# A change to a kernel

A Trainium2 kernel in raw Bass. Each change is traced through the code before it is run; then its result is given, and at the end why.

## The inputs

From the reference program:

~~~python
kernel_name = 'mk_dlrm_tower_d1_rec_r8_6a1820'
~~~

The reference program's inputs, by name, type and shape:

~~~text
dense_ctx: float32 [512, 16]
ids: int32 [512, 32]
tbl_0: float32 [125000, 32]
tbl_1: float32 [12500, 32]
tbl_2: float32 [125000, 32]
tbl_3: float32 [12500, 32]
tbl_4: float32 [125000, 32]
tbl_5: float32 [1000, 32]
tbl_6: float32 [1000, 32]
tbl_7: float32 [12500, 32]
tbl_8: float32 [1250, 32]
tbl_9: float32 [125000, 32]
tbl_10: float32 [1250, 32]
tbl_11: float32 [1250, 32]
tbl_12: float32 [1250, 32]
tbl_13: float32 [1000, 32]
tbl_14: float32 [125000, 32]
tbl_15: float32 [1250, 32]
tbl_16: float32 [125000, 32]
tbl_17: float32 [125000, 32]
tbl_18: float32 [1250, 32]
tbl_19: float32 [12500, 32]
tbl_20: float32 [1000, 32]
tbl_21: float32 [1250, 32]
tbl_22: float32 [1250, 32]
tbl_23: float32 [12500, 32]
tbl_24: float32 [12500, 32]
tbl_25: float32 [1250, 32]
tbl_26: float32 [1000, 32]
tbl_27: float32 [1000, 32]
tbl_28: float32 [12500, 32]
tbl_29: float32 [1000, 32]
tbl_30: float32 [1250, 32]
tbl_31: float32 [1000, 32]
W_top1: float32 [272, 512]
b_top1: float32 [512]
W_top2: float32 [512, 256]
b_top2: float32 [256]
W_top3: float32 [256, 1]
L0_rec_filter_0: float32 [1, 1024, 128]
L0_rec_filter_1: float32 [1, 4096, 128]
~~~

## The kernel

This version passes the check below.

~~~python
from contextlib import ExitStack
import concourse.bass as bass
from concourse import mybir
FIELDS, DIM, BATCH = 32, 32, 512
MAPS = 128
QUARTERS = 128 // FIELDS
ROWS = BATCH // QUARTERS
TILES = 4
CHUNKS = ROWS // TILES
COLS = TILES * 128
RUN = TILES * DIM
SHIFTS = 4
GROUPS = 4
BANK = 512
HEADS = BANK // MAPS
BANKS = FIELDS // HEADS
HALF = BANKS // 2
FEEDS = HALF * HEADS
DRING, ARING = 4, 2
CTX, TOP1, TOP2 = 16, 512, 256
T1, T2 = TOP1 // 128, TOP2 // 128
LEAD = 3
def dlrm_tower(nc, table, ids, offsets, dense, w0a, w0b, w0c, w1, wt1, bt1, wt2, bt2, wt3, select, out):
    fp32, f32r, i32 = mybir.dt.float32, mybir.dt.float32r, mybir.dt.int32
    ALU = mybir.AluOpType
    ACT = mybir.ActivationFunctionType
    AX = mybir.AxisListType
    with ExitStack() as ctx:
        def sb(name, shape, dt=fp32):
            return ctx.enter_context(nc.sbuf_tensor(name, shape, dt))
        def sem(name):
            return ctx.enter_context(nc.semaphore(name))
        x_rows = nc.dram_tensor("x_rows", (2, FIELDS + FIELDS // 2, COLS), fp32, kind="Internal").ap()
        raw_ids = sb("raw_ids", [128, ROWS], i32)
        offset = sb("offset", [128, 1], i32)
        all_ids = sb("all_ids", [128, ROWS], i32)
        row_ids = [sb(f"row_ids{p}", [128, TILES], i32) for p in range(2)]
        emb = [sb(f"emb{p}", [128, RUN]) for p in range(2)]
        weigh = [sb(f"weigh{p}", [128, TILES, FIELDS]) for p in range(2)]
        x_same = [sb(f"x_same{p}", [128, COLS]) for p in range(2)]
        x_shift = [sb(f"x_shift{p}", [128, GROUPS, COLS]) for p in range(2)]
        x_last = [sb(f"x_last{p}", [FIELDS, COLS]) for p in range(2)]
        z = [sb(f"z{p}", [128, GROUPS, COLS]) for p in range(2)]
        z_last = [sb(f"z_last{p}", [FIELDS, COLS]) for p in range(2)]
        v = sb("v", [128, GROUPS, MAPS])
        v_b = sb("v_b", [128, GROUPS, MAPS])
        v_last = sb("v_last", [FIELDS, MAPS])
        cur1 = [sb(f"cur1_{p}", [128, COLS]) for p in range(2)]
        cur_hi = [sb(f"cur_hi{p}", [128, COLS], f32r) for p in range(2)]
        cur_lo = [sb(f"cur_lo{p}", [128, COLS], f32r) for p in range(2)]
        w_raw = sb("w_raw", [128, FIELDS * MAPS])
        w_hi = sb("w_hi", [128, FIELDS * MAPS], f32r)
        w_lo = sb("w_lo", [128, FIELDS * MAPS], f32r)
        part = [sb(f"part{p}", [128, TILES, 2, MAPS]) for p in range(2)]
        prod = [sb(f"prod{p}", [128, FEEDS, MAPS]) for p in range(2)]
        side = [sb(f"side{p}", [128, TILES, MAPS]) for p in range(2)]
        both = sb("both", [128, TILES, MAPS])
        whole = sb("whole", [128, TILES, MAPS])
        cur2 = [sb(f"cur2_{p}", [128, TILES, MAPS]) for p in range(2)]
        sel = sb("sel", [128, QUARTERS])
        pool1 = sb("pool1", [128, BATCH])
        pool2 = sb("pool2", [128, BATCH])
        ctx_sb = sb("ctx_sb", [CTX, BATCH])
        wt1_sb = sb("wt1_sb", [128, 2, TOP1])
        wt1_ctx = sb("wt1_ctx", [CTX, TOP1])
        bt1_sb = sb("bt1_sb", [128, T1])
        wt2_sb = sb("wt2_sb", [128, T1, TOP2])
        bt2_sb = sb("bt2_sb", [128, T2])
        wt3_sb = sb("wt3_sb", [128, T2])
        h1 = sb("h1", [128, T1, BATCH])
        h2 = sb("h2", [128, T2, BATCH])
        y_sb = sb("y_sb", [1, BATCH])
        def ps(name):
            return ctx.enter_context(nc.psum_tensor(name, [128, BANK], fp32))
        t_dve = [ps(f"t_dve{r}") for r in range(DRING)]
        t_act = [ps(f"t_act{r}") for r in range(ARING)]
        acc1 = ps("acc1")
        acc_pool2 = ps("acc_pool2")
        ids_loaded, v_loaded, w_loaded, top_loaded = (
            sem("ids_loaded"), sem("v_loaded"), sem("w_loaded"), sem("top_loaded"))
        gathered = [sem(f"gathered{p}") for p in range(2)]
        rows_written = [sem(f"rows_written{p}") for p in range(2)]
        x_loaded = [sem(f"x_loaded{p}") for p in range(2)]
        out_written = sem("out_written")
        ids_ready = sem("ids_ready")
        row_ids_ready = sem("row_ids_ready")
        v_ready, wh_ready, wl_ready = sem("v_ready"), sem("wh_ready"), sem("wl_ready")
        weigh_ready = sem("weigh_ready")
        z_ready = sem("z_ready")
        layer1_done = sem("layer1_done")
        hi_ready, cur1_ready = sem("hi_ready"), sem("cur1_ready")
        lo_ready = sem("lo_ready")
        pool1_ready = sem("pool1_ready")
        dve_bank, act_bank = sem("dve_bank"), sem("act_bank")
        added = sem("added")
        weighed = sem("weighed")
        folded = sem("folded")
        side_ready = sem("side_ready")
        summed = sem("summed")
        cur2_ready = sem("cur2_ready")
        pool2_done = sem("pool2_done")
        pool2_ready = sem("pool2_ready")
        top1_done, top2_done, top3_done = sem("top1_done"), sem("top2_done"), sem("top3_done")
        h1_ready, h2_ready, y_ready = sem("h1_ready"), sem("h2_ready"), sem("y_ready")
        block = ctx.enter_context(nc.Block())
        def wait(eng, s, value):
            if not (isinstance(value, int) and value <= 0):
                eng.wait_ge(s, value)
        def over_chunks(eng, chunk, head=2, tail=2):
            for c in range(head):
                chunk(c, c % 2)
            with eng.Fori(head // 2, (CHUNKS - tail) // 2) as pair:
                for parity in range(2):
                    chunk(pair * 2 + parity, parity)
            for c in range(CHUNKS - tail, CHUNKS):
                chunk(c, c % 2)
        def before(c, parity):
            return (c - parity) // 2
        LOADS = 2 + GROUPS
        @block.sync
        def _(sp):
            sp.dma_start(raw_ids[:, :], ids).then_inc(ids_loaded, 16)
            sp.dma_start(offset[:, :], offsets).then_inc(ids_loaded, 16)
            def chunk(c, p):
                turn = before(c, p) + 1
                wait(sp, layer1_done, c - 1)
                sp.wait_ge(gathered[p], turn * (16 * TILES))
                rows = x_rows[p].rearrange("h (q c) -> q h c", q=QUARTERS)
                for q in range(QUARTERS):
                    sp.dma_start(rows[q, 0:FIELDS], emb[p][q * FIELDS:(q + 1) * FIELDS, :]).then_inc(rows_written[p], 16)
                for q in range(QUARTERS):
                    sp.dma_start(rows[q, FIELDS:FIELDS + FIELDS // 2],
                                 emb[p][q * FIELDS:q * FIELDS + FIELDS // 2, :]).then_inc(rows_written[p], 16)
                sp.wait_ge(rows_written[p], turn * (16 * 2 * QUARTERS))
                src = x_rows[p]
                first, stride = src.offset, COLS
                sp.dma_start(x_same[p][:, :],
                             bass.AP(src.tensor, first, [[0, SHIFTS], [stride, FIELDS], [1, COLS]])).then_inc(x_loaded[p], 16)
                for g in range(GROUPS):
                    sp.dma_start(x_shift[p][:, g, :],
                                 bass.AP(src.tensor, first + g * SHIFTS * stride,
                                         [[stride, SHIFTS], [stride, FIELDS], [1, COLS]])).then_inc(x_loaded[p], 16)
                sp.dma_start(x_last[p][:, :], src[FIELDS // 2:FIELDS + FIELDS // 2, :]).then_inc(x_loaded[p], 16)
            over_chunks(sp, chunk)
            sp.wait_ge(y_ready, 1)
            sp.dma_start(out, y_sb[:, :]).then_inc(out_written, 16)
            sp.wait_ge(out_written, 16)
        @block.gpsimd
        def _(pool):
            def stage(c, p):
                wait(pool, rows_written[p], before(c, p) * (16 * 2 * QUARTERS))
                wait(pool, weigh_ready, c - 1)
                nc.gpsimd.tensor_copy(row_ids[p][:, :], all_ids[:, bass.ds(c * TILES, TILES)]).then_inc(row_ids_ready, 1)
            def gather(p):
                for i in range(TILES):
                    nc.gpsimd.indirect_dma_start(
                        emb[p][:, i * DIM:(i + 1) * DIM], None, table,
                        bass.IndirectOffsetOnAxis(ap=row_ids[p][:, i:i + 1], axis=0)).then_inc(gathered[p], 16)
            def fold(c, i, p, staged=None):
                src = prod[i % 2]
                tile = c * TILES + i
                pool.wait_ge(weighed, (tile + 1) * HALF)
                left, step = FEEDS // 2, 0
                while left > 1:
                    nc.gpsimd.tensor_tensor(src[:, 0:left, :], src[:, 0:left, :], src[:, left:2 * left, :],
                                            ALU.add).then_inc(folded, 1)
                    step += 1
                    pool.wait_ge(folded, tile * 3 + step)
                    left //= 2
                if i == 0:
                    wait(pool, summed, (c - 1) * 2)
                if staged is not None:
                    pool.wait_ge(row_ids_ready, staged + 1)
                nc.gpsimd.tensor_tensor(side[p][:, i, :], src[:, 0, :], src[:, 1, :], ALU.add).then_inc(side_ready, 1)
            pool.wait_ge(ids_ready, 1)
            for c in range(LEAD):
                stage(c, c % 2)
                pool.wait_ge(row_ids_ready, c + 1)
                gather(c % 2)
            def chunk(c, p):
                ahead = not (isinstance(c, int) and c + LEAD >= CHUNKS)
                for i in range(TILES):
                    if ahead and i == 1:
                        stage(c + LEAD, (p + LEAD) % 2)
                    fold(c, i, p, staged=c + LEAD if ahead and i == 1 else None)
                    if ahead and i == 1:
                        gather((p + LEAD) % 2)
            over_chunks(pool, chunk, tail=4)
        @block.scalar
        def _(act):
            act.dma_start(v[:, :, :], w0a).then_inc(v_loaded, 16)
            act.dma_start(v_b[:, :, :], w0b).then_inc(v_loaded, 16)
            act.dma_start(v_last[:, :], w0c).then_inc(v_loaded, 16)
            for k in range(4):
                part_w = slice(k * FIELDS // 4, (k + 1) * FIELDS // 4)
                act.dma_start(w_raw[:, :].rearrange("m (h n) -> m h n", n=MAPS)[:, part_w, :],
                              w1[:, part_w, :]).then_inc(w_loaded, 16)
            act.dma_start(sel[:, :], select).then_inc(top_loaded, 16)
            act.dma_start(ctx_sb[:, :], dense).then_inc(top_loaded, 16)
            act.dma_start(wt1_sb[:, :, :], wt1[0:256, :].rearrange("(k p) n -> p k n", p=128)).then_inc(top_loaded, 16)
            act.dma_start(wt1_ctx[:, :], wt1[256:256 + CTX, :]).then_inc(top_loaded, 16)
            act.dma_start(bt1_sb[:, :], bt1).then_inc(top_loaded, 16)
            act.dma_start(wt2_sb[:, :, :], wt2.rearrange("(k p) n -> p k n", p=128)).then_inc(top_loaded, 16)
            act.dma_start(bt2_sb[:, :], bt2).then_inc(top_loaded, 16)
            act.dma_start(wt3_sb[:, :], wt3).then_inc(top_loaded, 16)
            act.wait_ge(w_loaded, 64)
            nc.scalar.activation(w_hi[:, :], w_raw[:, :], ACT.Copy).then_inc(wh_ready, 1)
            def relu1(c, p):
                act.wait_ge(layer1_done, c + 1)
                wait(act, act_bank, (c - 1) * (TILES * HALF))
                nc.scalar.activation(cur_hi[p][:, :].rearrange("m (i q d) -> m i q d", i=TILES, q=QUARTERS),
                                     acc1[:, :].rearrange("m (q i d) -> m i q d", i=TILES, q=QUARTERS),
                                     ACT.Relu).then_inc(hi_ready, 1)
                wait(act, pool1_ready, c - 1)
                nc.scalar.activation(cur1[p][:, :], acc1[:, :], ACT.Relu).then_inc(cur1_ready, 1)
            def weigh_tile(c, i, p):
                tile = c * TILES + i
                wait(act, side_ready, tile - 1)
                if i == 0:
                    act.wait_ge(weigh_ready, c + 1)
                for k in range(HALF):
                    act.wait_ge(act_bank, tile * HALF + k + 1)
                    for j in range(HEADS):
                        h = HEADS * (2 * k + 1) + j
                        last = nc.scalar.activation(prod[i % 2][:, HEADS * k + j, :],
                                                    t_act[k % ARING][:, j * MAPS:(j + 1) * MAPS], ACT.Copy,
                                                    scale=weigh[p][:, i, h:h + 1])
                    last.then_inc(weighed, 1)
            def chunk(c, p):
                for i in range(TILES):
                    weigh_tile(c, i, p)
                    if i == 1 and not (isinstance(c, int) and c + 1 >= CHUNKS):
                        relu1(c + 1, 1 - p)
            relu1(0, 0)
            over_chunks(act, chunk)
            act.wait_ge(top_loaded, 16 * 8)
            for f in range(T1):
                act.wait_ge(top1_done, f + 1)
                nc.scalar.activation(h1[:, f, :], t_dve[f][:, :], ACT.Relu, bias=bt1_sb[:, f:f + 1]).then_inc(h1_ready, 1)
            for f in range(T2):
                act.wait_ge(top2_done, f + 1)
                nc.scalar.activation(h2[:, f, :], t_act[f][:, :], ACT.Relu, bias=bt2_sb[:, f:f + 1]).then_inc(h2_ready, 1)
            act.wait_ge(top3_done, 1)
            nc.scalar.activation(y_sb[:, :], acc1[0:1, :], ACT.Copy).then_inc(y_ready, 1)
        @block.vector
        def _(dve):
            dve.wait_ge(ids_loaded, 32)
            nc.vector.tensor_tensor(all_ids[:, :], raw_ids[:, :], offset[:, 0:1].to_broadcast([128, ROWS]),
                                    ALU.add).then_inc(ids_ready, 1)
            def transpose(c, p):
                dve.wait_ge(gathered[p], (before(c, p) + 1) * (16 * TILES))
                wait(dve, weighed, (c - 1) * (TILES * HALF))
                wait(dve, added, (c - 1) * (TILES * FEEDS))
                nc.vector.transpose(weigh[p][:, :, :].rearrange("p i h -> p (i h)"), emb[p][:, :]).then_inc(weigh_ready, 1)
            def products(c, p, which):
                if which == 0:
                    dve.wait_ge(x_loaded[p], (before(c, p) + 1) * (16 * LOADS))
                    wait(dve, layer1_done, c - 1)
                if which < 2:
                    g = slice(which * 2, which * 2 + 2)
                    nc.vector.tensor_tensor(z[p][:, g, :], x_shift[p][:, g, :],
                                            x_same[p][:, None, :].to_broadcast([128, 2, COLS]),
                                            ALU.mult).then_inc(z_ready, 1)
                else:
                    nc.vector.tensor_tensor(z_last[p][:, :], x_last[p][:, :], x_same[p][0:FIELDS, :],
                                            ALU.mult).then_inc(z_ready, 1)
            def lower(c, p):
                dve.wait_ge(cur1_ready, c + 1)
                wait(dve, act_bank, (c - 1) * (TILES * HALF))
                nc.vector.tensor_tensor(
                    cur_lo[p][:, :].rearrange("m (i q d) -> m i q d", i=TILES, q=QUARTERS),
                    cur1[p][:, :].rearrange("m (q i d) -> m i q d", i=TILES, q=QUARTERS),
                    cur_hi[p][:, :].bitcast(fp32).rearrange("m (i q d) -> m i q d", i=TILES, q=QUARTERS),
                    ALU.subtract).then_inc(lo_ready, 1)
            def pooling1(c, p):
                dst = pool1[:, bass.ds(c * (TILES * QUARTERS), TILES * QUARTERS)]
                nc.vector.tensor_reduce(dst.rearrange("m (i q) -> m q i", q=QUARTERS),
                                        cur1[p][:, :].rearrange("m (q i d) -> m q i d", i=TILES, q=QUARTERS),
                                        AX.X, ALU.add).then_inc(pool1_ready, 1)
            def add_tile(c, i, p):
                tile = c * TILES + i
                if i == 0:
                    wait(dve, summed, (c - 1) * 2)
                    dve.wait_ge(weigh_ready, c + 1)
                for k in range(HALF):
                    dve.wait_ge(dve_bank, tile * HALF + k + 1)
                    for j in range(HEADS):
                        h, step = HEADS * 2 * k + j, HEADS * k + j
                        src = t_dve[k % DRING][:, j * MAPS:(j + 1) * MAPS]
                        dst = part[p][:, i, step % 2, :]
                        w = weigh[p][:, i, h:h + 1]
                        if step < 2:
                            nc.vector.tensor_scalar(dst, src, w, None, ALU.mult).then_inc(added, 1)
                        else:
                            dve.wait_ge(added, tile * FEEDS + step - 1)
                            nc.vector.scalar_tensor_tensor(dst, src, w, dst, ALU.mult, ALU.add).then_inc(added, 1)
            def finish(c, p):
                dve.wait_ge(added, (c + 1) * (TILES * FEEDS))
                nc.vector.tensor_tensor(both[:, :, :], part[p][:, :, 0, :], part[p][:, :, 1, :], ALU.add).then_inc(summed, 1)
                dve.wait_ge(side_ready, (c + 1) * TILES)
                dve.wait_ge(summed, c * 2 + 1)
                nc.vector.tensor_tensor(whole[:, :, :], both[:, :, :], side[p][:, :, :], ALU.add).then_inc(summed, 1)
                dve.wait_ge(summed, c * 2 + 2)
                wait(dve, pool2_done, c - 1)
                nc.vector.tensor_scalar(cur2[p][:, :, :], whole[:, :, :], 0.0, None, ALU.max).then_inc(cur2_ready, 1)
            def pooling2(c, p):
                dve.wait_ge(pool2_done, c + 1)
                width = TILES * QUARTERS
                nc.vector.tensor_copy(pool2[:, bass.ds(c * width, width)],
                                      acc_pool2[:, 0:width]).then_inc(pool2_ready, 1)
            dve.wait_ge(v_loaded, 48)
            for s in range(1, SHIFTS):
                rows = slice(s * FIELDS, (s + 1) * FIELDS)
                nc.vector.tensor_tensor(v[rows, 0, :], v[rows, 0, :], v_b[rows, 0, :], ALU.add).then_inc(v_ready, 1)
            nc.vector.tensor_tensor(v[:, 1:GROUPS, :], v[:, 1:GROUPS, :], v_b[:, 1:GROUPS, :], ALU.add).then_inc(v_ready, 1)
            transpose(0, 0)
            for which in range(3):
                products(0, 0, which)
            dve.wait_ge(wh_ready, 1)
            nc.vector.tensor_tensor(w_lo[:, :], w_raw[:, :], w_hi[:, :].bitcast(fp32), ALU.subtract).then_inc(wl_ready, 1)
            lower(0, 0)
            pooling1(0, 0)
            for which in range(3):
                products(1, 1, which)
            def chunk(c, p):
                fixed = isinstance(c, int)
                more1, more2 = not (fixed and c + 1 >= CHUNKS), not (fixed and c + 2 >= CHUNKS)
                add_tile(c, 0, p)
                if not (fixed and c == 0):
                    finish(c - 1, 1 - p)
                add_tile(c, 1, p)
                if more1:
                    transpose(c + 1, 1 - p)
                if more2:
                    products(c + 2, p, 0)
                add_tile(c, 2, p)
                if more1:
                    lower(c + 1, 1 - p)
                    pooling1(c + 1, 1 - p)
                if not (fixed and c == 0):
                    pooling2(c - 1, 1 - p)
                add_tile(c, 3, p)
                if more2:
                    products(c + 2, p, 1)
                    products(c + 2, p, 2)
            over_chunks(dve, chunk)
            finish(CHUNKS - 1, (CHUNKS - 1) % 2)
            pooling2(CHUNKS - 1, (CHUNKS - 1) % 2)
        @block.tensor
        def _(pe):
            def layer1(c, p, groups):
                if groups[0] == 0:
                    pe.wait_ge(z_ready, c * 3 + 3)
                    wait(pe, lo_ready, c)
                    wait(pe, cur1_ready, c)
                for g in groups:
                    if g < GROUPS:
                        last = nc.tensor.matmul(acc1[:, :], v[:, g, :], z[p][:, g, :], start=g == 0, stop=False)
                    else:
                        last = nc.tensor.matmul(acc1[:, :], v_last[:, :], z_last[p][:, :], start=False, stop=True)
                if groups[-1] == GROUPS:
                    last.then_inc(layer1_done, 1)
            def layer2(c, i, p):
                tile = c * TILES + i
                cols = slice(i * 128, (i + 1) * 128)
                if i == 0:
                    pe.wait_ge(hi_ready, c + 1)
                    pe.wait_ge(lo_ready, c + 1)
                for k in range(BANKS):
                    n = tile * HALF + k // 2
                    if k % 2 == 0:
                        bank, done = t_dve[(k // 2) % DRING], dve_bank
                        wait(pe, added, (n - DRING + 1) * HEADS)
                    else:
                        bank, done = t_act[(k // 2) % ARING], act_bank
                        wait(pe, weighed, n - ARING + 1)
                    w = slice(k * BANK, (k + 1) * BANK)
                    nc.tensor.matmul(bank[:, :], cur_hi[p][:, cols], w_hi[:, w], start=True, stop=False)
                    nc.tensor.matmul(bank[:, :], cur_hi[p][:, cols], w_lo[:, w], start=False, stop=False)
                    nc.tensor.matmul(bank[:, :], cur_lo[p][:, cols], w_hi[:, w], start=False, stop=True).then_inc(done, 1)
            def pooling(c, p):
                pe.wait_ge(cur2_ready, c + 1)
                wait(pe, pool2_ready, c)
                for i in range(TILES):
                    last = nc.tensor.matmul(acc_pool2[:, i * QUARTERS:(i + 1) * QUARTERS], cur2[p][:, i, :], sel[:, :],
                                            start=True, stop=True)
                last.then_inc(pool2_done, 1)
            pe.wait_ge(v_ready, SHIFTS)
            layer1(0, 0, range(GROUPS + 1))
            pe.wait_ge(wl_ready, 1)
            pe.wait_ge(top_loaded, 16 * 8)
            def chunk(c, p):
                fixed = isinstance(c, int)
                more = not (fixed and c + 1 >= CHUNKS)
                layer2(c, 0, p)
                if more:
                    layer1(c + 1, 1 - p, range(0, 2))
                layer2(c, 1, p)
                if more:
                    layer1(c + 1, 1 - p, range(2, GROUPS + 1))
                layer2(c, 2, p)
                if not (fixed and c == 0):
                    pooling(c - 1, 1 - p)
                layer2(c, 3, p)
            over_chunks(pe, chunk)
            pooling(CHUNKS - 1, (CHUNKS - 1) % 2)
            pe.wait_ge(added, CHUNKS * TILES * FEEDS)
            pe.wait_ge(weighed, CHUNKS * TILES * HALF)
            pe.wait_ge(pool1_ready, CHUNKS)
            pe.wait_ge(pool2_ready, CHUNKS)
            for f in range(T1):
                cols = slice(f * 128, (f + 1) * 128)
                nc.tensor.matmul(t_dve[f][:, :], wt1_ctx[:, cols], ctx_sb[:, :], start=True, stop=False)
                nc.tensor.matmul(t_dve[f][:, :], wt1_sb[:, 0, cols], pool1[:, :], start=False, stop=False)
                nc.tensor.matmul(t_dve[f][:, :], wt1_sb[:, 1, cols], pool2[:, :], start=False,
                                 stop=True).then_inc(top1_done, 1)
            for f in range(T2):
                for k in range(T1):
                    if f == 0:
                        pe.wait_ge(h1_ready, k + 1)
                    last = nc.tensor.matmul(t_act[f][:, :], wt2_sb[:, k, f * 128:(f + 1) * 128], h1[:, k, :],
                                            start=k == 0, stop=k == T1 - 1)
                last.then_inc(top2_done, 1)
            for k in range(T2):
                pe.wait_ge(h2_ready, k + 1)
                last = nc.tensor.matmul(acc1[0:1, :], wt3_sb[:, k:k + 1], h2[:, k, :], start=k == 0, stop=k == T2 - 1)
            last.then_inc(top3_done, 1)
def kernel(**inputs):
    import numpy as np
    import concourse.bacc as bacc
    from concourse import mybir
    from concourse.bass_utils import run_bass_kernel_spmd
    def host(name):
        return np.asarray(inputs[name])
    tables = [host(f"tbl_{f}") for f in range(FIELDS)]
    starts = np.concatenate([[0], np.cumsum([t.shape[0] for t in tables])[:-1]]).astype(np.int32)
    shift, field = np.arange(SHIFTS * GROUPS)[:, None], np.arange(FIELDS)[None, :]
    w0 = host("L0_rec_filter_0").reshape(FIELDS, FIELDS, MAPS)
    def by_group(a):
        return a.reshape(GROUPS, SHIFTS * FIELDS, MAPS).transpose(1, 0, 2)
    arrays = {
        "table": np.concatenate(tables),
        "ids": host("ids").reshape(QUARTERS, ROWS, FIELDS).transpose(0, 2, 1).reshape(128, ROWS),
        "offsets": np.tile(starts, QUARTERS)[:, None],
        "dense": host("dense_ctx").reshape(QUARTERS, ROWS, CTX).transpose(2, 1, 0).reshape(CTX, BATCH),
        "w0a": by_group(w0[field, (field + shift) % FIELDS]),
        "w0b": by_group(w0[(field + shift) % FIELDS, field]),
        "w0c": w0[np.arange(FIELDS), (np.arange(FIELDS) + FIELDS // 2) % FIELDS],
        "w1": host("L0_rec_filter_1").reshape(FIELDS, MAPS, MAPS).transpose(1, 0, 2),
        "wt1": host("W_top1"),
        "bt1": host("b_top1").reshape(T1, 128).T,
        "wt2": host("W_top2"),
        "bt2": host("b_top2").reshape(T2, 128).T,
        "wt3": host("W_top3").reshape(T2, 128).T,
        "select": np.repeat(np.eye(QUARTERS, dtype=np.float32), DIM, axis=0),
    }
    nc = bacc.Bacc("TRN2", target_bir_lowering=False, num_devices=1)
    given, args = {}, []
    for name, a in arrays.items():
        a = np.ascontiguousarray(a)
        given[f"{name}_dram"] = a
        args.append(nc.dram_tensor(f"{name}_dram", a.shape, mybir.dt.from_np(a.dtype), kind="ExternalInput").ap())
    args.append(nc.dram_tensor("y_dram", (1, BATCH), mybir.dt.float32, kind="ExternalOutput").ap())
    dlrm_tower(nc, *args)
    result = run_bass_kernel_spmd(nc, [given], core_ids=[0])
    y = result.results[0]["y_dram"]
    return y.reshape(ROWS, QUARTERS).T.reshape(BATCH, 1)
~~~

## The check

Each version is built for the chip and then run in the instruction-level simulator with its race detector on. The run must end, and the outputs must be finite and agree with the reference within bounds. A version can fail by a data race, a semaphore race, a deadlock, NaN or inf, wrong values, a read of memory that it has not written, or a refusal by the build. The simulator fills memory that was never written with NaN and refuses most reads of bytes that still belong to an earlier tile.

## Change 1, to the kernel above

~~~diff
--- before.py
+++ after.py
@@ -17,8 +17,10 @@
 HALF = BANKS // 2
 FEEDS = HALF * HEADS
 DRING, ARING = 4, 2
+TOP_PARTS = [slice(0, BATCH - TILES * QUARTERS), slice(BATCH - TILES * QUARTERS, BATCH)]
 CTX, TOP1, TOP2 = 16, 512, 256
 T1, T2 = TOP1 // 128, TOP2 // 128
+FOLDS = [(slice(2, 9), slice(9, 16)), (slice(2, 5), slice(5, 8)), (slice(2, 4), slice(4, 9, 4))]
 LEAD = 3
 def dlrm_tower(nc, table, ids, offsets, dense, w0a, w0b, w0c, w1, wt1, bt1, wt2, bt2, wt3, select, out):
     fp32, f32r, i32 = mybir.dt.float32, mybir.dt.float32r, mybir.dt.int32
@@ -39,12 +41,14 @@
         weigh = [sb(f"weigh{p}", [128, TILES, FIELDS]) for p in range(2)]
         x_same = [sb(f"x_same{p}", [128, COLS]) for p in range(2)]
         x_shift = [sb(f"x_shift{p}", [128, GROUPS, COLS]) for p in range(2)]
-        x_last = [sb(f"x_last{p}", [FIELDS, COLS]) for p in range(2)]
+        x_last = [sb(f"x_last{p}", [3 * FIELDS, COLS]) for p in range(2)]
         z = [sb(f"z{p}", [128, GROUPS, COLS]) for p in range(2)]
-        z_last = [sb(f"z_last{p}", [FIELDS, COLS]) for p in range(2)]
+        z_last = [sb(f"z_last{p}", [3 * FIELDS, COLS]) for p in range(2)]
+        z_parts = [sb(f"z_parts{p}", [3 * FIELDS, COLS], f32r) for p in range(2)]
         v = sb("v", [128, GROUPS, MAPS])
         v_b = sb("v_b", [128, GROUPS, MAPS])
-        v_last = sb("v_last", [FIELDS, MAPS])
+        v_last = sb("v_last", [3 * FIELDS, MAPS])
+        v_parts = sb("v_parts", [3 * FIELDS, MAPS], f32r)
         cur1 = [sb(f"cur1_{p}", [128, COLS]) for p in range(2)]
         cur_hi = [sb(f"cur_hi{p}", [128, COLS], f32r) for p in range(2)]
         cur_lo = [sb(f"cur_lo{p}", [128, COLS], f32r) for p in range(2)]
@@ -76,8 +80,8 @@
         t_act = [ps(f"t_act{r}") for r in range(ARING)]
         acc1 = ps("acc1")
         acc_pool2 = ps("acc_pool2")
-        ids_loaded, v_loaded, w_loaded, top_loaded = (
-            sem("ids_loaded"), sem("v_loaded"), sem("w_loaded"), sem("top_loaded"))
+        ids_loaded, v_loaded, w_loaded, sel_loaded, top_loaded = (
+            sem("ids_loaded"), sem("v_loaded"), sem("w_loaded"), sem("sel_loaded"), sem("top_loaded"))
         gathered = [sem(f"gathered{p}") for p in range(2)]
         rows_written = [sem(f"rows_written{p}") for p in range(2)]
         x_loaded = [sem(f"x_loaded{p}") for p in range(2)]
@@ -87,6 +91,8 @@
         v_ready, wh_ready, wl_ready = sem("v_ready"), sem("wh_ready"), sem("wl_ready")
         weigh_ready = sem("weigh_ready")
         z_ready = sem("z_ready")
+        z_rounded = sem("z_rounded")
+        z_parts_ready = sem("z_parts_ready")
         layer1_done = sem("layer1_done")
         hi_ready, cur1_ready = sem("hi_ready"), sem("cur1_ready")
         lo_ready = sem("lo_ready")
@@ -106,9 +112,11 @@
         def wait(eng, s, value):
             if not (isinstance(value, int) and value <= 0):
                 eng.wait_ge(s, value)
-        def over_chunks(eng, chunk, head=2, tail=2):
+        def over_chunks(eng, chunk, head=2, tail=2, after_head=None):
             for c in range(head):
                 chunk(c, c % 2)
+            if after_head is not None:
+                after_head()
             with eng.Fori(head // 2, (CHUNKS - tail) // 2) as pair:
                 for parity in range(2):
                     chunk(pair * 2 + parity, parity)
@@ -126,12 +134,11 @@
                 wait(sp, layer1_done, c - 1)
                 sp.wait_ge(gathered[p], turn * (16 * TILES))
                 rows = x_rows[p].rearrange("h (q c) -> q h c", q=QUARTERS)
-                for q in range(QUARTERS):
-                    sp.dma_start(rows[q, 0:FIELDS], emb[p][q * FIELDS:(q + 1) * FIELDS, :]).then_inc(rows_written[p], 16)
+                sp.dma_start(rows[:, 0:FIELDS], emb[p][:, :]).then_inc(rows_written[p], 16)
                 for q in range(QUARTERS):
                     sp.dma_start(rows[q, FIELDS:FIELDS + FIELDS // 2],
                                  emb[p][q * FIELDS:q * FIELDS + FIELDS // 2, :]).then_inc(rows_written[p], 16)
-                sp.wait_ge(rows_written[p], turn * (16 * 2 * QUARTERS))
+                sp.wait_ge(rows_written[p], turn * (16 * (1 + QUARTERS)))
                 src = x_rows[p]
                 first, stride = src.offset, COLS
                 sp.dma_start(x_same[p][:, :],
@@ -140,15 +147,25 @@
                     sp.dma_start(x_shift[p][:, g, :],
                                  bass.AP(src.tensor, first + g * SHIFTS * stride,
                                          [[stride, SHIFTS], [stride, FIELDS], [1, COLS]])).then_inc(x_loaded[p], 16)
-                sp.dma_start(x_last[p][:, :], src[FIELDS // 2:FIELDS + FIELDS // 2, :]).then_inc(x_loaded[p], 16)
-            over_chunks(sp, chunk)
+                sp.dma_start(x_last[p][:, :],
+                             bass.AP(src.tensor, first + FIELDS // 2 * stride,
+                                     [[0, 3], [stride, FIELDS], [1, COLS]])).then_inc(x_loaded[p], 16)
+            def top_loads():
+                sp.dma_start(ctx_sb[:, :], dense).then_inc(top_loaded, 16)
+                sp.dma_start(wt1_sb[:, :, :], wt1[0:256, :].rearrange("(k p) n -> p k n", p=128)).then_inc(top_loaded, 16)
+                sp.dma_start(wt1_ctx[:, :], wt1[256:256 + CTX, :]).then_inc(top_loaded, 16)
+                sp.dma_start(bt1_sb[:, :], bt1).then_inc(top_loaded, 16)
+                sp.dma_start(wt2_sb[:, :, :], wt2.rearrange("(k p) n -> p k n", p=128)).then_inc(top_loaded, 16)
+                sp.dma_start(bt2_sb[:, :], bt2).then_inc(top_loaded, 16)
+                sp.dma_start(wt3_sb[:, :], wt3).then_inc(top_loaded, 16)
+            over_chunks(sp, chunk, after_head=top_loads)
             sp.wait_ge(y_ready, 1)
             sp.dma_start(out, y_sb[:, :]).then_inc(out_written, 16)
             sp.wait_ge(out_written, 16)
         @block.gpsimd
         def _(pool):
             def stage(c, p):
-                wait(pool, rows_written[p], before(c, p) * (16 * 2 * QUARTERS))
+                wait(pool, rows_written[p], before(c, p) * (16 * (1 + QUARTERS)))
                 wait(pool, weigh_ready, c - 1)
                 nc.gpsimd.tensor_copy(row_ids[p][:, :], all_ids[:, bass.ds(c * TILES, TILES)]).then_inc(row_ids_ready, 1)
             def gather(p):
@@ -156,27 +173,32 @@
                     nc.gpsimd.indirect_dma_start(
                         emb[p][:, i * DIM:(i + 1) * DIM], None, table,
                         bass.IndirectOffsetOnAxis(ap=row_ids[p][:, i:i + 1], axis=0)).then_inc(gathered[p], 16)
+            def lower_last(c, p):
+                mid = slice(FIELDS, 2 * FIELDS)
+                pool.wait_ge(z_rounded, c + 1)
+                nc.gpsimd.tensor_tensor(z_parts[p][mid, :], z_last[p][mid, :], z_parts[p][mid, :].bitcast(fp32),
+                                        ALU.subtract).then_inc(z_parts_ready, 1)
             def fold(c, i, p, staged=None):
                 src = prod[i % 2]
                 tile = c * TILES + i
                 pool.wait_ge(weighed, (tile + 1) * HALF)
-                left, step = FEEDS // 2, 0
-                while left > 1:
-                    nc.gpsimd.tensor_tensor(src[:, 0:left, :], src[:, 0:left, :], src[:, left:2 * left, :],
-                                            ALU.add).then_inc(folded, 1)
-                    step += 1
-                    pool.wait_ge(folded, tile * 3 + step)
-                    left //= 2
+                for step, (dst, other) in enumerate(FOLDS):
+                    if step > 0:
+                        pool.wait_ge(folded, tile * len(FOLDS) + step)
+                    nc.gpsimd.tensor_tensor(src[:, dst, :], src[:, dst, :], src[:, other, :], ALU.add).then_inc(folded, 1)
+                pool.wait_ge(folded, (tile + 1) * len(FOLDS))
                 if i == 0:
                     wait(pool, summed, (c - 1) * 2)
                 if staged is not None:
                     pool.wait_ge(row_ids_ready, staged + 1)
-                nc.gpsimd.tensor_tensor(side[p][:, i, :], src[:, 0, :], src[:, 1, :], ALU.add).then_inc(side_ready, 1)
+                nc.gpsimd.tensor_tensor(side[p][:, i, :], src[:, 2, :], src[:, 3, :], ALU.add).then_inc(side_ready, 1)
             pool.wait_ge(ids_ready, 1)
             for c in range(LEAD):
                 stage(c, c % 2)
                 pool.wait_ge(row_ids_ready, c + 1)
                 gather(c % 2)
+            lower_last(0, 0)
+            lower_last(1, 1)
             def chunk(c, p):
                 ahead = not (isinstance(c, int) and c + LEAD >= CHUNKS)
                 for i in range(TILES):
@@ -185,24 +207,20 @@
                     fold(c, i, p, staged=c + LEAD if ahead and i == 1 else None)
                     if ahead and i == 1:
                         gather((p + LEAD) % 2)
+                if not (isinstance(c, int) and c + 2 >= CHUNKS):
+                    lower_last(c + 2, p)
             over_chunks(pool, chunk, tail=4)
         @block.scalar
         def _(act):
             act.dma_start(v[:, :, :], w0a).then_inc(v_loaded, 16)
             act.dma_start(v_b[:, :, :], w0b).then_inc(v_loaded, 16)
-            act.dma_start(v_last[:, :], w0c).then_inc(v_loaded, 16)
+            act.dma_start(v_last[:, :], bass.AP(w0c.tensor, w0c.offset, [[0, 3], [MAPS, FIELDS], [1, MAPS]])
+                          ).then_inc(v_loaded, 16)
+            act.dma_start(sel[:, :], select).then_inc(sel_loaded, 16)
             for k in range(4):
                 part_w = slice(k * FIELDS // 4, (k + 1) * FIELDS // 4)
                 act.dma_start(w_raw[:, :].rearrange("m (h n) -> m h n", n=MAPS)[:, part_w, :],
                               w1[:, part_w, :]).then_inc(w_loaded, 16)
-            act.dma_start(sel[:, :], select).then_inc(top_loaded, 16)
-            act.dma_start(ctx_sb[:, :], dense).then_inc(top_loaded, 16)
-            act.dma_start(wt1_sb[:, :, :], wt1[0:256, :].rearrange("(k p) n -> p k n", p=128)).then_inc(top_loaded, 16)
-            act.dma_start(wt1_ctx[:, :], wt1[256:256 + CTX, :]).then_inc(top_loaded, 16)
-            act.dma_start(bt1_sb[:, :], bt1).then_inc(top_loaded, 16)
-            act.dma_start(wt2_sb[:, :, :], wt2.rearrange("(k p) n -> p k n", p=128)).then_inc(top_loaded, 16)
-            act.dma_start(bt2_sb[:, :], bt2).then_inc(top_loaded, 16)
-            act.dma_start(wt3_sb[:, :], wt3).then_inc(top_loaded, 16)
             act.wait_ge(w_loaded, 64)
             nc.scalar.activation(w_hi[:, :], w_raw[:, :], ACT.Copy).then_inc(wh_ready, 1)
             def relu1(c, p):
@@ -213,15 +231,20 @@
                                      ACT.Relu).then_inc(hi_ready, 1)
                 wait(act, pool1_ready, c - 1)
                 nc.scalar.activation(cur1[p][:, :], acc1[:, :], ACT.Relu).then_inc(cur1_ready, 1)
+            def round_last(c, p):
+                act.wait_ge(z_ready, c * 3 + 1)
+                wait(act, layer1_done, c - 1)
+                nc.scalar.activation(z_parts[p][:, :], z_last[p][:, :], ACT.Copy).then_inc(z_rounded, 1)
             def weigh_tile(c, i, p):
                 tile = c * TILES + i
                 wait(act, side_ready, tile - 1)
+                wait(act, added, (tile - 2) * FEEDS + 2)
                 if i == 0:
                     act.wait_ge(weigh_ready, c + 1)
                 for k in range(HALF):
                     act.wait_ge(act_bank, tile * HALF + k + 1)
                     for j in range(HEADS):
-                        h = HEADS * (2 * k + 1) + j
+                        h = HEADS * 2 * k + j
                         last = nc.scalar.activation(prod[i % 2][:, HEADS * k + j, :],
                                                     t_act[k % ARING][:, j * MAPS:(j + 1) * MAPS], ACT.Copy,
                                                     scale=weigh[p][:, i, h:h + 1])
@@ -231,16 +254,23 @@
                     weigh_tile(c, i, p)
                     if i == 1 and not (isinstance(c, int) and c + 1 >= CHUNKS):
                         relu1(c + 1, 1 - p)
+                    if i == 2 and not (isinstance(c, int) and c + 2 >= CHUNKS):
+                        round_last(c + 2, p)
+            round_last(0, 0)
             relu1(0, 0)
+            round_last(1, 1)
             over_chunks(act, chunk)
-            act.wait_ge(top_loaded, 16 * 8)
-            for f in range(T1):
-                act.wait_ge(top1_done, f + 1)
-                nc.scalar.activation(h1[:, f, :], t_dve[f][:, :], ACT.Relu, bias=bt1_sb[:, f:f + 1]).then_inc(h1_ready, 1)
-            for f in range(T2):
-                act.wait_ge(top2_done, f + 1)
-                nc.scalar.activation(h2[:, f, :], t_act[f][:, :], ACT.Relu, bias=bt2_sb[:, f:f + 1]).then_inc(h2_ready, 1)
-            act.wait_ge(top3_done, 1)
+            act.wait_ge(top_loaded, 16 * 7)
+            for turn, cols in enumerate(TOP_PARTS):
+                for f in range(T1):
+                    act.wait_ge(top1_done, turn * T1 + f + 1)
+                    nc.scalar.activation(h1[:, f, cols], t_dve[f][:, cols], ACT.Relu,
+                                         bias=bt1_sb[:, f:f + 1]).then_inc(h1_ready, 1)
+                for f in range(T2):
+                    act.wait_ge(top2_done, turn * T2 + f + 1)
+                    nc.scalar.activation(h2[:, f, cols], t_act[f][:, cols], ACT.Relu,
+                                         bias=bt2_sb[:, f:f + 1]).then_inc(h2_ready, 1)
+            act.wait_ge(top3_done, 2)
             nc.scalar.activation(y_sb[:, :], acc1[0:1, :], ACT.Copy).then_inc(y_ready, 1)
         @block.vector
         def _(dve):
@@ -253,7 +283,7 @@
                 wait(dve, added, (c - 1) * (TILES * FEEDS))
                 nc.vector.transpose(weigh[p][:, :, :].rearrange("p i h -> p (i h)"), emb[p][:, :]).then_inc(weigh_ready, 1)
             def products(c, p, which):
-                if which == 0:
+                if which == 2:
                     dve.wait_ge(x_loaded[p], (before(c, p) + 1) * (16 * LOADS))
                     wait(dve, layer1_done, c - 1)
                 if which < 2:
@@ -262,7 +292,7 @@
                                             x_same[p][:, None, :].to_broadcast([128, 2, COLS]),
                                             ALU.mult).then_inc(z_ready, 1)
                 else:
-                    nc.vector.tensor_tensor(z_last[p][:, :], x_last[p][:, :], x_same[p][0:FIELDS, :],
+                    nc.vector.tensor_tensor(z_last[p][:, :], x_last[p][:, :], x_same[p][0:3 * FIELDS, :],
                                             ALU.mult).then_inc(z_ready, 1)
             def lower(c, p):
                 dve.wait_ge(cur1_ready, c + 1)
@@ -285,12 +315,15 @@
                 for k in range(HALF):
                     dve.wait_ge(dve_bank, tile * HALF + k + 1)
                     for j in range(HEADS):
-                        h, step = HEADS * 2 * k + j, HEADS * k + j
+                        h, step = HEADS * (2 * k + 1) + j, HEADS * k + j
                         src = t_dve[k % DRING][:, j * MAPS:(j + 1) * MAPS]
                         dst = part[p][:, i, step % 2, :]
                         w = weigh[p][:, i, h:h + 1]
                         if step < 2:
-                            nc.vector.tensor_scalar(dst, src, w, None, ALU.mult).then_inc(added, 1)
+                            if step == 0:
+                                dve.wait_ge(weighed, tile * HALF + 1)
+                            nc.vector.scalar_tensor_tensor(dst, src, w, prod[i % 2][:, step, :],
+                                                           ALU.mult, ALU.add).then_inc(added, 1)
                         else:
                             dve.wait_ge(added, tile * FEEDS + step - 1)
                             nc.vector.scalar_tensor_tensor(dst, src, w, dst, ALU.mult, ALU.add).then_inc(added, 1)
@@ -313,14 +346,19 @@
                 rows = slice(s * FIELDS, (s + 1) * FIELDS)
                 nc.vector.tensor_tensor(v[rows, 0, :], v[rows, 0, :], v_b[rows, 0, :], ALU.add).then_inc(v_ready, 1)
             nc.vector.tensor_tensor(v[:, 1:GROUPS, :], v[:, 1:GROUPS, :], v_b[:, 1:GROUPS, :], ALU.add).then_inc(v_ready, 1)
+            nc.vector.tensor_copy(v_parts[:, :], v_last[:, :]).then_inc(v_ready, 1)
+            low = slice(2 * FIELDS, 3 * FIELDS)
+            dve.wait_ge(v_ready, SHIFTS + 1)
+            nc.vector.tensor_tensor(v_parts[low, :], v_last[low, :], v_parts[low, :].bitcast(fp32),
+                                    ALU.subtract).then_inc(v_ready, 1)
             transpose(0, 0)
-            for which in range(3):
-                products(0, 0, which)
             dve.wait_ge(wh_ready, 1)
             nc.vector.tensor_tensor(w_lo[:, :], w_raw[:, :], w_hi[:, :].bitcast(fp32), ALU.subtract).then_inc(wl_ready, 1)
+            for which in (2, 0, 1):
+                products(0, 0, which)
             lower(0, 0)
             pooling1(0, 0)
-            for which in range(3):
+            for which in (2, 0, 1):
                 products(1, 1, which)
             def chunk(c, p):
                 fixed = isinstance(c, int)
@@ -332,6 +370,7 @@
                 if more1:
                     transpose(c + 1, 1 - p)
                 if more2:
+                    products(c + 2, p, 2)
                     products(c + 2, p, 0)
                 add_tile(c, 2, p)
                 if more1:
@@ -342,7 +381,6 @@
                 add_tile(c, 3, p)
                 if more2:
                     products(c + 2, p, 1)
-                    products(c + 2, p, 2)
             over_chunks(dve, chunk)
             finish(CHUNKS - 1, (CHUNKS - 1) % 2)
             pooling2(CHUNKS - 1, (CHUNKS - 1) % 2)
@@ -350,16 +388,17 @@
         def _(pe):
             def layer1(c, p, groups):
                 if groups[0] == 0:
-                    pe.wait_ge(z_ready, c * 3 + 3)
                     wait(pe, lo_ready, c)
                     wait(pe, cur1_ready, c)
                 for g in groups:
                     if g < GROUPS:
-                        last = nc.tensor.matmul(acc1[:, :], v[:, g, :], z[p][:, g, :], start=g == 0, stop=False)
+                        if g % 2 == 0:
+                            pe.wait_ge(z_ready, c * 3 + 2 + g // 2)
+                        nc.tensor.matmul(acc1[:, :], v[:, g, :], z[p][:, g, :], start=g == 0, stop=False)
                     else:
-                        last = nc.tensor.matmul(acc1[:, :], v_last[:, :], z_last[p][:, :], start=False, stop=True)
-                if groups[-1] == GROUPS:
-                    last.then_inc(layer1_done, 1)
+                        pe.wait_ge(z_parts_ready, c + 1)
+                        nc.tensor.matmul(acc1[:, :], v_parts[:, :], z_parts[p][:, :], start=False,
+                                         stop=True).then_inc(layer1_done, 1)
             def layer2(c, i, p):
                 tile = c * TILES + i
                 cols = slice(i * 128, (i + 1) * 128)
@@ -368,7 +407,7 @@
                     pe.wait_ge(lo_ready, c + 1)
                 for k in range(BANKS):
                     n = tile * HALF + k // 2
-                    if k % 2 == 0:
+                    if k % 2 == 1:
                         bank, done = t_dve[(k // 2) % DRING], dve_bank
                         wait(pe, added, (n - DRING + 1) * HEADS)
                     else:
@@ -385,10 +424,10 @@
                     last = nc.tensor.matmul(acc_pool2[:, i * QUARTERS:(i + 1) * QUARTERS], cur2[p][:, i, :], sel[:, :],
                                             start=True, stop=True)
                 last.then_inc(pool2_done, 1)
-            pe.wait_ge(v_ready, SHIFTS)
+            pe.wait_ge(v_ready, SHIFTS + 2)
             layer1(0, 0, range(GROUPS + 1))
             pe.wait_ge(wl_ready, 1)
-            pe.wait_ge(top_loaded, 16 * 8)
+            pe.wait_ge(sel_loaded, 16)
             def chunk(c, p):
                 fixed = isinstance(c, int)
                 more = not (fixed and c + 1 >= CHUNKS)
@@ -403,28 +442,32 @@
                     pooling(c - 1, 1 - p)
                 layer2(c, 3, p)
             over_chunks(pe, chunk)
-            pooling(CHUNKS - 1, (CHUNKS - 1) % 2)
-            pe.wait_ge(added, CHUNKS * TILES * FEEDS)
-            pe.wait_ge(weighed, CHUNKS * TILES * HALF)
+            pe.wait_ge(top_loaded, 16 * 7)
             pe.wait_ge(pool1_ready, CHUNKS)
-            pe.wait_ge(pool2_ready, CHUNKS)
-            for f in range(T1):
-                cols = slice(f * 128, (f + 1) * 128)
-                nc.tensor.matmul(t_dve[f][:, :], wt1_ctx[:, cols], ctx_sb[:, :], start=True, stop=False)
-                nc.tensor.matmul(t_dve[f][:, :], wt1_sb[:, 0, cols], pool1[:, :], start=False, stop=False)
-                nc.tensor.matmul(t_dve[f][:, :], wt1_sb[:, 1, cols], pool2[:, :], start=False,
-                                 stop=True).then_inc(top1_done, 1)
-            for f in range(T2):
-                for k in range(T1):
-                    if f == 0:
-                        pe.wait_ge(h1_ready, k + 1)
-                    last = nc.tensor.matmul(t_act[f][:, :], wt2_sb[:, k, f * 128:(f + 1) * 128], h1[:, k, :],
-                                            start=k == 0, stop=k == T1 - 1)
-                last.then_inc(top2_done, 1)
-            for k in range(T2):
-                pe.wait_ge(h2_ready, k + 1)
-                last = nc.tensor.matmul(acc1[0:1, :], wt3_sb[:, k:k + 1], h2[:, k, :], start=k == 0, stop=k == T2 - 1)
-            last.then_inc(top3_done, 1)
+            for turn, cols in enumerate(TOP_PARTS):
+                if turn == 1:
+                    pooling(CHUNKS - 1, (CHUNKS - 1) % 2)
+                pe.wait_ge(pool2_ready, CHUNKS - 1 + turn)
+                for f in range(T1):
+                    pe.wait_ge(added, (CHUNKS * TILES * HALF - DRING + f + 1) * HEADS)
+                    rows = slice(f * 128, (f + 1) * 128)
+                    nc.tensor.matmul(t_dve[f][:, cols], wt1_ctx[:, rows], ctx_sb[:, cols], start=True, stop=False)
+                    nc.tensor.matmul(t_dve[f][:, cols], wt1_sb[:, 0, rows], pool1[:, cols], start=False, stop=False)
+                    nc.tensor.matmul(t_dve[f][:, cols], wt1_sb[:, 1, rows], pool2[:, cols], start=False,
+                                     stop=True).then_inc(top1_done, 1)
+                pe.wait_ge(weighed, CHUNKS * TILES * HALF)
+                for f in range(T2):
+                    for k in range(T1):
+                        if f == 0:
+                            pe.wait_ge(h1_ready, turn * T1 + k + 1)
+                        last = nc.tensor.matmul(t_act[f][:, cols], wt2_sb[:, k, f * 128:(f + 1) * 128], h1[:, k, cols],
+                                                start=k == 0, stop=k == T1 - 1)
+                    last.then_inc(top2_done, 1)
+                for k in range(T2):
+                    pe.wait_ge(h2_ready, turn * T2 + k + 1)
+                    last = nc.tensor.matmul(acc1[0:1, cols], wt3_sb[:, k:k + 1], h2[:, k, cols],
+                                            start=k == 0, stop=k == T2 - 1)
+                last.then_inc(top3_done, 1)
 def kernel(**inputs):
     import numpy as np
     import concourse.bacc as bacc
~~~

### Trace

1. The diff, in order.
   - Constants: `TOP_PARTS` is columns 0:496 and 496:512 (TILES*QUARTERS = 16). `FOLDS` is three slice pairs over `prod`.
   - Buffers: `x_last`, `z_last`, `v_last` grow to 96 partitions. `z_parts` (two) and `v_parts` are new, f32r.
   - Semaphores: `sel_loaded`, `z_rounded`, `z_parts_ready` are new. `over_chunks` gains `after_head`.
   - SP: one DMA replaces four into `x_rows`, `x_last` is loaded in three copies, and the seven top loads move here.
   - Pool: `lower_last` is new; `fold` works on slots 2..15.
   - Act: `v_last` is loaded three times over, `round_last` is new, even banks are weighed, the tail runs in two turns.
   - DVE: products run in order 2, 0, 1; odd banks are added, seeded from `prod` slots 0 and 1; `v_parts` is built.
   - PE: finer `z_ready` waits, the last group from parts, swapped bank parity, top layers in two turns.

2. Space. Free-dimension bytes count, so 32 to 96 partitions costs nothing. `z_parts` adds 2*2048 and `v_parts` adds 512. The tensors total about 186.5 KB per partition against about 208 KiB usable. Closed. PSUM remains 4+2+1+1 = 8 banks.

3. SP counts. A turn now has 1+4 = 5 writes; SP waits `turn * (16 * (1 + QUARTERS))` = 80 and `stage` waits multiples of 80. The view `rows[:, 0:FIELDS]` is (q, h, c) = (4, 32, 128), walked in the order of `emb` partitions q*32+h. Its other side is [128,128], the same count; the unchanged `x_same` load likewise pairs [128,512] with a three-dim pattern. Loads: 1+4+1 = 6 = `LOADS`. `x_last` starts at row 16 and covers rows 16..47, all written.

4. Is `x_last[p]` or `x_rows[p]` overwritten too early? SP chunk c waits `layer1_done` c-1, so layer1(c-2) is complete. That matmul waited `z_parts_ready` c-1 and `z_ready` (c-2)*3+3, which follow every product of c-2, and the first product waited all six loads. Closed.

5. Arithmetic of the parts. `round_last` writes 96 rows of rounded z; `lower_last` turns rows 32..63 into z minus rounded z. `v_parts` is rounded on 0..63 and the remainder on 64..95. K=96 gives hi*hi + hi*lo + lo*hi; only lo*lo is lost. The writers precede the reader: `v_ready` is 3+1+1+1 = 6 = `SHIFTS + 2`, and the subtract waits 5. The operands of each subtract start on one quadrant, as the Trainium skill's Vector page asks of two SBUF inputs. GpSimd touches only SBUF.

6. Order around `z_parts[p]`. `round_last(c)` waits `z_ready` 3c+1. Each chunk issues product 2 first, so for c=0, 1, 31 the values 1, 4, 94 are exactly that product. It also waits `layer1_done` c-1, past the PE read of c-2. `lower_last(c)` waits `z_rounded` c+1 and PE waits `z_parts_ready` c+1. For groups 0 and 2 PE waits 3c+2 and 3c+3, matching products 0 and 1. Closed by these counts.

7. Start-up cycle? Pool does three stages and gathers; stage(2,0) needs `rows_written[0]` 80 and `weigh_ready` 1. DVE transposes before it waits for `wh_ready`, so that is met. Then product (0,2) gives `round_last(0,0)`, `lower_last(0,0)`, layer1(0), `relu1(0,0)`, `lower(0,0)`, product (1,2), `round_last(1,1)`, `lower_last(1,1)`. PE layer2(0,0) starts on hi, lo, wl and `sel_loaded`; its later `t_act` banks wait for `weighed` 1 and 2, which Act raises after `round_last(1,1)`. No cycle.

8. Middle trip, c=10. PE's second part of layer1(11) needs `z_parts_ready` 12, from `lower_last(11)` at the end of Pool chunk 9. That needs `round_last(11)` in Act chunk 9 after tile 2, which needs DVE product (11,2) after add_tile(9,1), which needs SP chunk 11: `layer1_done` 10 and gather(11) in Pool chunk 8. All are earlier. In that gather, `stage(11)` needs `weigh_ready` 10, transpose(9), in DVE chunk 8 after add_tile(8,1). That tile needs Act tile (8,1), which needs `side_ready` 32, all folds of chunk 7. No backward edge. Last trips: Pool and Act both stop at c+2 = 31.

9. Bank parity. PE sends even k to `t_act`, odd to `t_dve`; Act uses h = 4*2k+j, DVE 4*(2k+1)+j: matched. Ring waits use n = tile*4 + k//2, unchanged and still right.

10. Suspicion: the last bank of a tile, k=7, now raises `dve_bank`, yet `relu1` and `lower` guard `cur_hi` and `cur_lo` by `act_bank`. At c=2, `act_bank` 16 proves only k=6 of tile 3. Is k=7 still reading `cur_hi[0]`? `relu1` first does `act.wait_ge(layer1_done, c + 1)` = 3, raised by layer1(2), issued after layer2(1,1) and so after layer2(0,3). The Trainium skill's TensorE page states that matmuls start and complete in program order, so k=7 is finished. `lower` follows through `cur1_ready`. Closed by `layer1_done`.

11. Seeds. FEEDS = 16. DVE waits `weighed` tile*4+1, so slots 0..3 are written. The folds: 2..8 += 9..15; 2..4 += 5..7; 2,3 += 4,8 (`slice(4,9,4)` names 4 and 8). What remains, 2 and 3, goes to `side`. Every slot is counted once and 0, 1 are never written by Pool. `folded` is 3 per tile, with a wait between steps.

12. Does Act overwrite slots 0, 1 before DVE reads them? `wait(act, added, (tile - 2) * FEEDS + 2)` covers steps 0 and 1 of tile-2 in the same `prod` half: tile 2 waits 2, tile 127 waits 2002. The other slots have `side_ready` tile-1. DVE tile t needs Act tile t, which needs DVE tile t-2: no cycle. `scalar_tensor_tensor` has one PSUM tensor input, which is legal.

13. Top layers. The seven SP loads match 16*7; `sel` has its own semaphore. Turn 0 reads `pool2` 0:496 after `pool2_ready` 31 while pooling2(31) writes only 496:512. `added` for f=0..3 is 509*4 to 512*4, freeing `t_dve[f]`. `pooling(31)` is issued at turn 1, and DVE waits on it only after its last add, so PE is not blocked.

14. Turn 1 reuses banks. PE has waited `h1_ready` 4 and `h2_ready` 2 in turn 0, so Act's reads of `t_dve` and `t_act` are over. `start=True` on `acc1[0:1, 496:512]` clears bits, not data, as the Trainium skill's PSUM page says, so columns 0:496 survive. Act waits `top3_done` 2. The earlier `acc1` read is covered by `pool1_ready` 32. Closed.

15. Weighing. No fault was found. The riskiest new access is DVE's read of `prod` slots 0 and 1 beside Act's refill, closed by the `added` wait in `weigh_tile`; next is the parity swap, closed by `layer1_done`. What remains is builder acceptance of an f32r output on GpSimd and of an f32r matmul closing an fp32 group, on which the Trainium skill does not say. The forecast is a pass.

Verdict before the run: it passes the check (chance of passing: 88 in 100).

### Result

The version failed with a data race.

~~~text
RaceCondition: Serialization hazard (Pool instruction with Q7 core 2 reading SBUF partitions 32-47 then Pool instruction with Q7 core 0 reading SBUF partitions 32-47): the earlier instruction completes at semaphore $105 >= 128 and engine Pool has only waited for $105 >= 64 when the current instruction issues; two Q7 cores both reading, or both writing, the same 16 SBUF partitions at the same time can corrupt data and hang the Pool engine (seen on trn2 hardware). Make the Pool engine wait for the earlier instruction's completion before it issues the current one.
Earlier instruction:
I-211 :  PL DMACopy out=[dt.float32@emb0_set+96:[[128, 128], [1, 32]]] in=[dt.float32@table_dram_set:[[32, 983000], [1, 32]], dt.int32@row_ids0_set+3:[[4, 128], [1, 1]], R[Pool_last_index_209]] queue=qPoolDynamic mode=Copy oob_is_err=True cce_op=AluOpType.bypass single_packet=False ant_dge_precooked=False  update:S[gathered0]+=16
Current instruction:
I-213 :  PL TensorTensor wait:S[z_rounded]>=1 out=[dt.float32r@z_parts0_set+16384:[[512, 32], [1, 512]]] in=[dt.float32@z_last0_set+16384:[[512, 32], [1, 512]], dt.float32@z_parts0_set+16384:[[512, 32], [1, 512]]] op=AluOpType.subtract  update:S[z_parts_ready]++1
~~~

## Trying a fix

I-211 is the fourth gather of chunk 2 in the LEAD loop; gathered0 reaches 128 when it completes, and Pool has waited only for 64. Its index read covers 128 partitions, so Q7 core 2 reads 32-47. I-213 is lower_last(0, 0), which the change added: its operands start at partition 32, and cores count from there, so core 0 reads 32-47. The z_rounded wait does not order that gather. `mid = slice(FIELDS, 2 * FIELDS)` sets this off, and the unwaited last `side_ready` add before each later lower_last, or a fold after it, meets the same mismatch. The remainder must start at partition 0, where every Pool instruction gives a core the same partitions. Waits or explicit drains would have to guard both sides of every call, except between the first two, which follow each other. v_parts is rounded on blocks 0 and 1, so either may face the z remainder.

~~~diff
--- before.py
+++ after.py
@@ -175,5 +175,5 @@
                         bass.IndirectOffsetOnAxis(ap=row_ids[p][:, i:i + 1], axis=0)).then_inc(gathered[p], 16)
             def lower_last(c, p):
-                mid = slice(FIELDS, 2 * FIELDS)
+                mid = slice(0, FIELDS)
                 pool.wait_ge(z_rounded, c + 1)
                 nc.gpsimd.tensor_tensor(z_parts[p][mid, :], z_last[p][mid, :], z_parts[p][mid, :].bitcast(fp32),
~~~

Cores 0 and 1 now take partitions 0-15 and 16-31 in lower_last, as they do in the gathers, stage copies and folds, so the mismatch is gone at all calls. The three blocks give lo*hi, hi*hi and hi*lo, the same sum. Counts, waits and space stay as they were. The remaining risk is a fault later in the run that this early stop hid, in the seeds, the f32r group or the two-turn tail; their counts were traced without finding one. Chance of passing: 89 in 100.

The patched version passed the check.

The pass confirms that starting both operands of `lower_last` at partition 0 removes the reported hazard, and that the rearranged parts give values within bounds; the patched version was not run on a chip. It cures the fault, adds no wait and gives up nothing of the change. One clause of the try is too wide: "before each later lower_last" does not hold for `lower_last(1, 1)`, which directly follows `lower_last(0, 0)`.

## Why change 1 failed

The deciding rule, that two Q7 cores must not both read, or both write, the same 16 partitions at once, comes from the message. The Trainium skill's GPSIMD page adds that consecutive Pool instructions are no barrier between cores. Before the change, the Pool operands in the printed code all started at partition 0, so one core served the same partitions in each instruction and no wait was needed for this. A trn2 chip could be harmed too: the message reports corruption and Pool hangs.

The trace in hindsight. Step 5 left the gap, with a true sentence that does not bear on the fault: "The operands of each subtract start on one quadrant, as the Trainium skill's Vector page asks". That is a VectorE rule, and one subtract runs on GpSimd. The step closed that one with "GpSimd touches only SBUF" and never asked which Q7 core serves partitions 32..63. Step 7 listed the gathers before `lower_last(0,0)` but looked only for a cycle.

The printed code showed both halves: `mid` starts at 32, while `row_ids[p][:, i:i + 1]` covers all partitions from 0. Following the wait on `z_rounded` back through `z_ready` and `x_loaded` leads to SP's first wait on `gathered[0]`, for 64, which leaves out the gathers of chunk 2.

Step 15 was the false step: it held that only builder acceptance remained, while the order of Pool's own instructions had not been checked. Its doubt about the f32r output on GpSimd did not decide the case: the patched version keeps that output dtype and passes.

To carry over. When a change adds a Pool compute instruction whose operands start at a partition other than 0, work out which Q7 core serves each 16 partitions and compare with the Pool instructions before and after it, gathers included. Where different cores both read, or both write, the same 16 partitions, or one reads what another wrote, look for a wait that proves the earlier instruction complete.
